# A change to a kernel

A Trainium2 kernel in raw Bass. Each change is traced through the code before it is run; then its result is given, and at the end why.

## The inputs

From the reference program:

~~~python
kernel_name = 'mk_adj_preln_d2_adj_r2_643c5d'
_drawn_inputs = setup_inputs
def setup_inputs(seed: int=0):
    np.random.seed(seed)
    _w = jnp.asarray
    def _rec_inputs():
        import jax
        import jax.numpy as jnp
        _gk = jax.random.key(seed)
        x = -0.000929 + 1 * jax.random.normal(jax.random.fold_in(_gk, 1), (4096, 128), jnp.float32)
        _w = (1.0 + jnp.arange(4096, dtype=jnp.float32)) ** (-0.5)
        _w = _w / _w.mean()
        _pij = jnp.clip(0.00195312 * _w[:, None] * _w[None, :], 0.0, 1.0)
        _a = jax.random.uniform(jax.random.fold_in(_gk, 2), (4096, 4096)) < _pij
        _a = jnp.logical_or(_a, jnp.eye(4096, dtype=bool))
        _af = _a.astype(jnp.float32)
        _af = _af * jax.random.uniform(jax.random.fold_in(_gk, 3), (4096, 4096), jnp.float32, 0.05, 1)
        adj = _af
        return (x, adj)
    x, adj = _rec_inputs()
    def _L0_gnn_setup():
        import jax, jax.numpy as jnp
        import numpy as np
        N, E, D = (4096, 4096, 128)
        key = jax.random.key(seed)
        k1, k2 = jax.random.split(key)
        X = jax.random.normal(k1, (N, D), dtype=jnp.float32)
        H = jax.random.uniform(k2, (N, E), dtype=jnp.float32)
        return {'X': X, 'H': H}
    _L0_gnn_all = _L0_gnn_setup()
    _L0_gnn_in = {k: v for k, v in _L0_gnn_all.items() if k in ()}
    del _L0_gnn_all
    def _L1_gnn_setup():
        import jax, jax.numpy as jnp
        import numpy as np
        N = 8192
        U = 128
        AVG_DEGREE = 32
        key = jax.random.key(seed)
        kx, ka, kw = jax.random.split(key, 3)
        x = jax.random.normal(kx, (N, U), dtype=jnp.float32)
        adj = (jax.random.uniform(ka, (N, N)) < AVG_DEGREE / N).astype(jnp.float32)
        W = jax.random.normal(kw, (U, U), dtype=jnp.float32) * 0.05
        b = jnp.zeros((U,), dtype=jnp.float32)
        return {'x': x, 'adj': adj, 'W': W, 'b': b}
    _L1_gnn_all = _L1_gnn_setup()
    _L1_gnn_in = {k: v for k, v in _L1_gnn_all.items() if k in ('W', 'b')}
    del _L1_gnn_all
    return {'x': x, 'adj': adj, 'L1_gnn_W': _L1_gnn_in['W'], 'L1_gnn_b': _L1_gnn_in['b']}
def setup_inputs(seed=0):
    import zlib
    import numpy as np
    out = dict(_drawn_inputs(seed))
    spreads = {'L1_gnn_b': (0.0, 0.1)}
    factors = {}
    for name, (base, spread) in spreads.items():
        noise = np.random.default_rng([zlib.crc32(name.encode()), seed]).standard_normal(out[name].shape)
        drawn = base * np.exp(spread * noise) if base else spread * noise
        out[name] = jnp.asarray(drawn.astype(out[name].dtype))
    for name, factor in factors.items():
        out[name] = (out[name] * factor).astype(out[name].dtype)
    return out
~~~

## The kernel

This version passes the check below.

~~~python
import concourse.bass as bass
from concourse import mybir
from contextlib import ExitStack
P = 128
N = 4096
NT = N // P
EPS = 1e-5
FLT_MAX = 3.4028234663852886e38
SLAB = 256
SC = SLAB // P
RG = 8
NG = NT // RG
NS = N // SLAB
ITEMS = NS * NG
UNITS = 2
UT = RG // UNITS
RAW = 3
TRING = 6
LAG = 5
BODY = 12
TURNS = (ITEMS - NG) // BODY
POOL_UNITS = {(0, 1), (2, 1)}
HC = 2
GT = 4
N3G = NT // GT
SB = 32
QUARTERS = 4
QC = N // QUARTERS
BC = QC // (P // SB)
UC = 2
W3 = NT // UC
WQ = W3 // QUARTERS
TURNED3 = 8
RING3 = 4
GROUP = GT * P
EARLY3 = 2
WHOLE3 = (1, 4, 7, 9, 12, 14)
SP_BLOCKS = (0, 1)
ACT_BLOCKS = (2, 3)
def build(nc, x_in, adj, w_in, b_in, out):
    f32, f32r = mybir.dt.float32, mybir.dt.float32r
    ALU, ACT, AX = mybir.AluOpType, mybir.ActivationFunctionType, mybir.AxisListType
    x_tiles = x_in.rearrange("(t p) d -> p t d", p=P)
    out_tiles = out.rearrange("(t p) d -> p t d", p=P)
    adj_tiles = adj.rearrange("(t p) c -> p t c", p=P)
    adj_blocks = adj.rearrange("(t p) c -> p t c", p=SB)
    ctx = ExitStack()
    with ctx:
        def sb(name, shape, dt=f32, into=ctx):
            return into.enter_context(nc.sbuf_tensor(name, shape, dt))
        def ps(name, shape):
            return ctx.enter_context(nc.psum_tensor(name, shape, f32))
        def sem(name):
            return ctx.enter_context(nc.semaphore(name))
        x = sb("x", [P, NT, P])
        f_hi = sb("f_hi", [P, NT, P], f32r)
        f_lo = sb("f_lo", [P, NT, P], f32r)
        n1T = sb("n1T", [P, N])
        ident = sb("ident", [P, P])
        w = sb("w", [P, P])
        bias = sb("bias", [P, P])
        h2_hi = sb("h2_hi", [P, SC, P], f32r)
        h2_lo = sb("h2_lo", [P, SC, P], f32r)
        msgT = sb("msgT", [P, SLAB])
        u = sb("u", [P, 2, HC, P])
        degp = sb("degp", [P, BODY // NG, SC, NG])
        deg = sb("deg", [P, 5, SC])
        stats = sb("stats", [P, RG, 6])
        mv = sb("mv", [P, HC, 2])
        norm = sb("norm", [P, 4, HC])
        consts = sb("consts", [P, 3])
        mv0 = msgT[:, 0:2 * NT].rearrange("p (t two) -> p t two", two=2)
        norm0 = msgT[:, 2 * NT:6 * NT].rearrange("p (n t) -> p n t", n=4)
        h_rows = n1T[:, :].rearrange("p (t d) -> p t d", d=P)
        UNIT = RG * P
        sweep1, sweep2 = ExitStack(), ExitStack()
        at_hi = sb("at_hi", [P, TRING * SC, UNIT], f32r, into=sweep1)
        at_lo = sb("at_lo", [P, TRING * SC, UNIT], f32r, into=sweep1)
        raw = sb("raw", [P, RAW, RG, SLAB], into=sweep1)
        a_hi = sb("a_hi", [P, UNITS, UT, SLAB], f32r, into=sweep1)
        a_lo = sb("a_lo", [P, UNITS, UT, SLAB], f32r, into=sweep1)
        sweep1.close()
        raw3 = {n: sb(f"raw3_{n}", [P, GROUP // SB, BC], into=sweep2) for n in (2, 3)}
        at3_hi = sb("at3_hi", [P, RING3, UC, GROUP], f32r, into=sweep2)
        turned = {n: sb(f"turned{n}", [P, UC, GROUP], into=sweep2) for n in range(2, TURNED3)}
        tail = sb("tail", [P, 3, GROUP], into=sweep2)
        spare = sb("spare", [P, GROUP], into=sweep2)
        at3_lo = sb("at3_lo", [P, RING3, UC, GROUP], f32r, into=sweep2)
        for n in (0, 1):
            raw3[n] = sb(f"raw3_{n}", [P, GROUP // SB, BC], into=sweep2)
        for n in (0, 1):
            turned[n] = sb(f"turned{n}", [P, UC, GROUP], into=sweep2)
        sweep2.close()
        t_ps = ps("t_ps", [P, 2, RG * P])
        p1_ps = ps("p1_ps", [P, 512])
        m_ps = ps("m_ps", [P, 512])
        p2_ps = ps("p2_ps", [P, 2, 512])
        x_loaded = [sem(f"x_loaded{n}") for n in range(4)]
        consts_ready = sem("consts_ready")
        pool_const = sem("pool_const")
        raw_loaded = [sem(f"raw_loaded{n}") for n in range(RAW)]
        a_hi_ready = sem("a_hi_ready")
        a_lo_dve = sem("a_lo_dve")
        a_lo_pool = sem("a_lo_pool")
        p1_done = sem("p1_done")
        t_done = sem("t_done")
        at_hi_ready = sem("at_hi_ready")
        at_lo_ready = sem("at_lo_ready")
        p2_done = sem("p2_done")
        n1_summed = sem("n1_summed")
        msgT_copied = sem("msgT_copied")
        msg_turned = sem("msg_turned")
        norm_ready = sem("norm_ready")
        u_ready = sem("u_ready")
        mv_ready = sem("mv_ready")
        pool_step = sem("pool_step")
        h_hi_ready = sem("h_hi_ready")
        h_ready = sem("h_ready")
        n1_zeroed = sem("n1_zeroed")
        h2_ready = sem("h2_ready")
        dve_step = sem("dve_step")
        act_step = sem("act_step")
        xw_done = sem("xw_done")
        z_ready = sem("z_ready")
        silu_done = sem("silu_done")
        x1_ready = sem("x1_ready")
        raw3_loaded = [sem(f"raw3_loaded{n}") for n in range(QUARTERS)]
        t3_done = sem("t3_done")
        at3_hi_ready = sem("at3_hi_ready")
        at3_lo_ready = sem("at3_lo_ready")
        m3_done = sem("m3_done")
        n2_copied = sem("n2_copied")
        y_ready = sem("y_ready")
        y_out = [sem("w_in_y_out"), sem("b_in_y_out")]
        block = ctx.enter_context(nc.Block())
        def per_item(i, j, rate, extra=0):
            return i * (BODY * rate) + (rate * j + extra)
        def slab_of(i, j):
            return i * (BODY // NG) + j // NG
        def lo_count(i, j, last_u, pool):
            def mine(g, n):
                return ((g, n) in POOL_UNITS) == pool
            per_slab = sum(mine(g, n) for g in range(NG) for n in range(UNITS))
            here = sum(mine(g, n) for g in range(NG) for n in range(UNITS)
                       if (g, n) <= (j % NG, last_u))
            return i * (per_slab * (BODY // NG)) + (per_slab * (j // NG) + here)
        def wait(eng, s, value):
            if not (isinstance(value, int) and value <= 0):
                eng.wait_ge(s, value)
        def wait_lo(eng, i, j, n):
            if (j % NG, n) in POOL_UNITS:
                eng.wait_ge(a_lo_pool, lo_count(i, j, n, True))
            else:
                eng.wait_ge(a_lo_dve, lo_count(i, j, n, False))
        def first_sweep(eng, item):
            for j in range(NG):
                item(0, j)
            with eng.Fori(0, TURNS) as i:
                for j in range(NG, NG + BODY):
                    item(i, j)
        def split_count(g, j):
            return g * (W3 - len(WHOLE3)) + sum(n <= j and n not in WHOLE3 for n in range(W3))
        def turned_free(eng, g, j):
            if isinstance(g, int) and g * W3 + j < TURNED3:
                return
            back = (j - TURNED3) % W3
            if back in WHOLE3:
                eng.wait_ge(m3_done, g * W3 + (j - TURNED3 + 1))
            else:
                used = split_count(g, j - TURNED3) if j >= TURNED3 else split_count(g - 1, back)
                eng.wait_ge(at3_lo_ready, used)
        def load3(eng, g, q, b):
            eng.dma_start(raw3[q][b * SB:(b + 1) * SB],
                          adj_blocks[:, bass.ds(g * (GROUP // SB), GROUP // SB),
                                     q * QC + b * BC:q * QC + (b + 1) * BC]).then_inc(raw3_loaded[q], 16)
        def second_sweep(eng, group):
            group(0, 0, True)
            with eng.Fori(1, N3G - 2, 2) as g:
                group(g, 1, False)
                group(g + 1, 0, False)
            group(N3G - 1, 1, False)
        def a_lo_unit(eng, i, j, n, done):
            eng.wait_ge(a_hi_ready, per_item(i, j, UNITS, n + 1))
            src = raw[:, j % RAW, n * UT:(n + 1) * UT, :]
            eng.tensor_tensor(a_lo[:, n], src, a_hi[:, n].bitcast(f32), ALU.subtract).then_inc(done, 1)
        @block.sync
        def _(sp):
            def load(i, j):
                if j >= RAW:
                    sp.wait_ge(p1_done, per_item(i, j - RAW, UNITS, UNITS))
                g = j % NG
                sp.dma_start(raw[:, j % RAW],
                             adj_tiles[:, g * RG:(g + 1) * RG, bass.ds(slab_of(i, j) * SLAB, SLAB)])\
                  .then_inc(raw_loaded[j % RAW], 16)
            for j in range(NG):
                rows = slice(j * RG, (j + 1) * RG)
                sp.dma_start(x[:, rows], x_tiles[:, rows]).then_inc(x_loaded[j], 16)
                if j < RAW:
                    load(0, j)
            load(0, RAW)
            with sp.Fori(0, TURNS) as i:
                for j in range(NG, NG + BODY):
                    load(i, j)
            def group(g, parity, first):
                for q in range(QUARTERS):
                    if first:
                        sp.wait_ge(*[(p1_done, ITEMS * UNITS), (p1_done, ITEMS * UNITS),
                                     (p2_done, 61 + 3), (p2_done, 63 + 3)][q])
                    else:
                        sp.wait_ge(t3_done, g * W3 + WQ * (q + 1 - QUARTERS))
                    for b in SP_BLOCKS:
                        load3(sp, g, q, b)
            second_sweep(sp, group)
        @block.tensor
        def _(pe):
            def three(out_ap, hi_w, lo_w, hi_m, lo_m, start, stop):
                pe.matmul(out_ap, hi_w, hi_m, start=start, stop=False)
                pe.matmul(out_ap, hi_w, lo_m, start=False, stop=False)
                return pe.matmul(out_ap, lo_w, hi_m, start=False, stop=stop)
            def transposes(i, j):
                pe.wait_ge(raw_loaded[j % RAW], i * (16 * BODY // RAW) + 16 * (j // RAW + 1))
                for c in range(SC):
                    if j > 0:
                        pe.wait_ge(at_lo_ready, per_item(i, j, SC, SC + c - 1))
                    for t in range(RG):
                        mm = pe.transpose(t_ps[:, c, t * P:(t + 1) * P],
                                          raw[:, j % RAW, t, c * P:(c + 1) * P], ident[:, :])
                    mm.then_inc(t_done, 1)
            def turn_message(i, j):
                pe.wait_ge(msgT_copied, slab_of(i, j))
                for c in range(SC):
                    mm = pe.transpose(m_ps[:, c * P:(c + 1) * P], msgT[:, c * P:(c + 1) * P], ident[:, :])
                mm.then_inc(msg_turned, 1)
            def p1(i, j):
                if j % NG == 0:
                    wait(pe, msgT_copied, slab_of(i, j))
                for n in range(UNITS):
                    if j < NG and isinstance(i, int):
                        pe.wait_ge(h_ready, j * UNITS + n + 1)
                    pe.wait_ge(a_hi_ready, per_item(i, j, UNITS, n + 1))
                    wait_lo(pe, i, j, n)
                    for t in range(UT):
                        r = (j % NG) * RG + n * UT + t
                        mm = three(p1_ps[:, 0:SLAB], f_hi[:, r], f_lo[:, r], a_hi[:, n, t], a_lo[:, n, t],
                                   r == 0, r == NT - 1)
                    mm.then_inc(p1_done, 1)
            def p2(i, j, run, dst=p2_ps, back=1):
                pe.wait_ge(h2_ready, slab_of(i, j) + 2)
                pe.wait_ge(at_lo_ready, per_item(i, j, SC, 2 * SC))
                pe.wait_ge(n1_summed, run + 2 - back)
                halves = dst if dst is p2_ps else dst.rearrange("p (h n) -> p h n", h=2)
                for half in range(2):
                    cols = slice(half * 512, (half + 1) * 512)
                    for c in range(SC):
                        slot = (j % TRING) * SC + c
                        mm = three(halves[:, half], h2_hi[:, c], h2_lo[:, c],
                                   at_hi[:, slot, cols], at_lo[:, slot, cols], c == 0, c == SC - 1)
                mm.then_inc(p2_done, 1)
            pe.wait_ge(consts_ready, 1)
            for j in range(NG):
                transposes(0, j)
                p1(0, j)
            with pe.Fori(0, TURNS) as i:
                for j in range(NG, NG + BODY):
                    transposes(i, j)
                    if j % NG == 0:
                        turn_message(i, j)
                    p1(i, j)
                    p2(i, j - LAG, per_item(i, j, 1, -NG))
            def features_w(dst, nodes, done):
                for t in range(GT):
                    mm = pe.matmul(dst[:, t * P:(t + 1) * P], nodes(t), w[:, :], start=True, stop=True)
                mm.then_inc(done, 1)
            def xw(e):
                pe.wait_ge(n1_summed, ITEMS - 1 + e // 2)
                wait(pe, z_ready, e - 1)
                features_w([p1_ps, m_ps][e % 2], lambda t: n1T[:, (e * GT + t) * P:(e * GT + t + 1) * P], xw_done)
            def m3(g, parity, j, first):
                if first:
                    pe.wait_ge(x1_ready, j // 2 + 1)
                acc, start, stop = p2_ps[:, parity, :], j == 0, j == W3 - 1
                if j in WHOLE3:
                    pe.wait_ge(t3_done, g * W3 + (j + 1))
                    for c in range(UC):
                        mm = pe.matmul(acc, n1T[:, (UC * j + c) * P:(UC * j + c + 1) * P],
                                       turned[j % TURNED3][:, c], start=False, stop=False)
                else:
                    pe.wait_ge(at3_hi_ready, split_count(g, j))
                    for c in range(UC):
                        pe.matmul(acc, f_hi[:, UC * j + c], at3_hi[:, j % RING3, c],
                                  start=start and c == 0, stop=False)
                        pe.matmul(acc, f_lo[:, UC * j + c], at3_hi[:, j % RING3, c], start=False, stop=False)
                    pe.wait_ge(at3_lo_ready, split_count(g, j))
                    for c in range(UC):
                        mm = pe.matmul(acc, f_hi[:, UC * j + c], at3_lo[:, j % RING3, c],
                                       start=False, stop=stop and c == UC - 1)
                mm.then_inc(m3_done, 1)
            def xw3(g):
                pe.wait_ge(n2_copied, g + 1)
                pe.wait_ge(z_ready, g + 8)
                features_w(p1_ps, lambda t: tail[:, 0, t * P:(t + 1) * P], xw_done)
            pe.wait_ge(y_out[0], 16)
            turn_message(0, ITEMS)
            p2(0, ITEMS - LAG, ITEMS - NG)
            pe.wait_ge(at_lo_ready, (ITEMS + 1) * SC)
            for g in range(NG):
                p2(0, ITEMS - NG + g, ITEMS - NG + 1 + g, dst=[t_ps[:, 0, :], p2_ps][g % 2], back=2)
                if g >= 1:
                    xw(2 * g - 2)
                    xw(2 * g - 1)
            xw(6)
            xw(7)
            def group(g, parity, first):
                for j in range(W3):
                    m3(g, parity, j, first)
                    if j == 2 and not first:
                        xw3(g - 1)
            second_sweep(pe, group)
            xw3(N3G - 1)
        @block.scalar
        def _(act):
            act.dma_start(w[:, :], w_in).then_inc(y_out[0], 16)
            act.dma_start(bias[:, :], b_in.rearrange("(a d) -> a d", a=1).to_broadcast([P, P])).then_inc(y_out[1], 16)
            def relu(src, dst, hi, scale_shift):
                for t in range(HC):
                    for to in (dst,) if hi is None else (dst, hi):
                        ins = act.activation(to[:, t], src[:, t], ACT.Relu, bias=scale_shift[:, 3, t:t + 1],
                                             scale=scale_shift[:, 2, t:t + 1])
                ins.then_inc(u_ready, 1)
            def head(n):
                act.wait_ge(norm_ready, n * HC // RG + 1)
                tiles = slice(n * HC, (n + 1) * HC)
                relu(x[:, tiles], h_rows[:, tiles], None, norm0[:, :, tiles])
            def item(i, j):
                act.wait_ge(raw_loaded[j % RAW], i * (16 * BODY // RAW) + 16 * (j // RAW + 1))
                for n in range(UNITS):
                    wait(act, p1_done, per_item(i, j, UNITS, n + 1 - UNITS))
                    act.activation(a_hi[:, n], raw[:, j % RAW, n * UT:(n + 1) * UT, :], ACT.Copy)\
                       .then_inc(a_hi_ready, 1)
                if j % NG == 1 and j > NG:
                    slab_relu(slab_of(i, j), per_item(i, j - 1, 1, -NG + 2))
                if j == 0:
                    for n in range(RG // HC):
                        head(n)
                if j >= NG:
                    act.wait_ge(p2_done, per_item(i, j, 1, -NG + 1))
                for c in range(SC):
                    act.wait_ge(t_done, per_item(i, j, SC, c + 1))
                    act.activation(at_hi[:, (j % TRING) * SC + c, :], t_ps[:, c, :], ACT.Copy,
                                   accum_out=degp[:, (j // NG) % (BODY // NG), c, j % NG:j % NG + 1])\
                       .then_inc(at_hi_ready, 1)
                if j < NG - 1:
                    for n in range((j + 1) * RG // HC, (j + 2) * RG // HC):
                        head(n)
                if j % NG == NG - 1:
                    act.wait_ge(p1_done, per_item(i, j, UNITS, UNITS))
                    wait(act, msg_turned, slab_of(i, j))
                    act.activation(msgT[:, :], p1_ps[:, 0:SLAB], ACT.Copy).then_inc(msgT_copied, 1)
            def slab_relu(s, p2_before):
                act.wait_ge(norm_ready, s + NG)
                act.wait_ge(h2_ready, s)
                act.wait_ge(p2_done, p2_before)
                relu(u[:, 1], u[:, 0], h2_hi, norm)
            first_sweep(act, item)
            slab_relu(NS, ITEMS - NG + 2)
            act.wait_ge(p1_done, ITEMS * UNITS)
            def x1_hi(e):
                act.wait_ge(z_ready, e + 1)
                z = n1T[:, e * GROUP:(e + 1) * GROUP]
                act.activation(z, z, ACT.Silu).then_inc(act_step, 1)
                act.wait_ge(act_step, e + 1)
                act.activation(f_hi[:, e * GT:(e + 1) * GT], z.rearrange("p (t d) -> p t d", d=P), ACT.Copy)\
                   .then_inc(silu_done, 1)
            def hi3(g, j):
                if j in WHOLE3:
                    return
                act.wait_ge(t3_done, g * W3 + (j + 1))
                if not (isinstance(g, int) and g * W3 + j < RING3):
                    act.wait_ge(m3_done, g * W3 + (j - RING3 + 1))
                act.activation(at3_hi[:, j % RING3], turned[j % TURNED3][:, :, :], ACT.Copy)\
                   .then_inc(at3_hi_ready, 1)
            def loads(g, q):
                for b in ACT_BLOCKS:
                    load3(act, g, q, b)
            loads(0, 0)
            loads(0, 1)
            for e in range(4):
                x1_hi(e)
                if e % 2 == 1:
                    act.wait_ge(p2_done, 63 + e)
                    loads(0, 2 + e // 2)
            for j in range(EARLY3):
                hi3(0, j)
            for e in range(4, 8):
                x1_hi(e)
            def group(g, parity, first):
                for j in range(EARLY3 if first else 0, W3):
                    hi3(g, j)
                    if j % WQ == 0 and j > 0 and not (isinstance(g, int) and g == N3G - 1):
                        loads(g + 1, j // WQ - 1)
                    elif j == 0:
                        loads(g, QUARTERS - 1)
                    if j == 2 and not first:
                        copy_n2(g - 1, 1 - parity)
                    if j == 8 and not first:
                        silu3(g - 1, 1 - parity)
                    if j == 12 and not first:
                        store(g - 1, 1 - parity)
            def store(g, parity):
                act.wait_ge(y_ready, g + 1)
                act.dma_start(out_tiles[:, bass.ds(g * GT, GT), :],
                              tail[:, 1 + parity].rearrange("p (t d) -> p t d", d=P)).then_inc(y_out[parity], 16)
            def copy_n2(g, parity):
                act.wait_ge(m3_done, (g + 1) * W3)
                act.wait_ge(p2_done, 63 + 3)
                act.wait_ge(xw_done, g + 8)
                act.activation(tail[:, 0], p2_ps[:, parity, :], ACT.Copy).then_inc(n2_copied, 1)
            def silu3(g, parity):
                act.wait_ge(z_ready, g + 9)
                z = tail[:, 1 + parity]
                act.activation(z, z, ACT.Silu).then_inc(silu_done, 1)
            second_sweep(act, group)
            copy_n2(N3G - 1, 1)
            silu3(N3G - 1, 1)
            store(N3G - 1, 1)
            for stores in y_out:
                act.wait_ge(stores, 16 * (N3G // 2 + 1))
        SLAB_STEPS = 7
        HEAD_STEPS = NG
        @block.vector
        def _(dve):
            def chained(base):
                count = [0]
                def step(ins, between=lambda: None):
                    count[0] += 1
                    ins.then_inc(dve_step, 1)
                    between()
                    dve.wait_ge(dve_step, base + count[0])
                return step, count
            def statistics(step, src, dst, n):
                for t in range(n):
                    ins = dve.bn_stats(stats[:, t, :], src[:, t])
                step(ins)
                for t in range(n):
                    ins = dve.bn_aggr(dst[:, t, :], stats[:, t, :])
                ins.then_inc(mv_ready, 1)
            head_step, head_count = chained(0)
            def head_statistics(b):
                dve.wait_ge(x_loaded[b], 16)
                wait(dve, mv_ready, b)
                tiles = slice(b * RG, (b + 1) * RG)
                statistics(head_step, x[:, tiles], mv0[:, tiles], RG)
            def head_split(n):
                dve.wait_ge(u_ready, (n + 1) * UT // HC)
                tiles = slice(n * UT, (n + 1) * UT)
                dve.tensor_copy(f_hi[:, tiles], h_rows[:, tiles]).then_inc(h_hi_ready, 1)
            def slab_norm(i, j, work):
                s = slab_of(i, j)
                turn = (j // NG - 1) % (BODY // NG)
                chain, count = chained((s - 1) * SLAB_STEPS + HEAD_STEPS)
                def step(ins, n=None):
                    chain(ins, (lambda: work(n)) if n is not None else lambda: None)
                dve.wait_ge(at_hi_ready, per_item(i, j, SC))
                dve.wait_ge(u_ready, s - 1 + NT // HC)
                total, inv, clamped, finite, inv_deg = (deg[:, n, :] for n in range(5))
                step(dve.tensor_reduce(total, degp[:, turn], AX.X, ALU.add), 0)
                step(dve.reciprocal(inv, total), 1)
                step(dve.tensor_scalar(clamped, inv, -FLT_MAX, FLT_MAX, ALU.max, ALU.min), 2)
                step(dve.tensor_tensor(finite, inv, clamped, ALU.is_equal), 3)
                step(dve.tensor_tensor(inv_deg, clamped, finite, ALU.mult), 4)
                dve.wait_ge(msg_turned, s)
                for c in range(SC):
                    row = x[:, bass.ds((s - 1) * SC + c, 1), :]
                    ins = dve.scalar_tensor_tensor(
                        out=u[:, 1, c:c + 1, :], in0=m_ps[:, c * P:(c + 1) * P].rearrange("p (a d) -> p a d", a=1),
                        scalar=inv_deg[:, c:c + 1], in1=row, op0=ALU.mult, op1=ALU.add)
                step(ins)
                for c in range(SC):
                    ins = dve.bn_stats(stats[:, c, :], u[:, 1, c])
                step(ins)
                dve.tensor_scalar(x[:, bass.ds((s - 1) * SC, SC), :], u[:, 1], 1.0, None, ALU.mult)
                for c in range(SC):
                    ins = dve.bn_aggr(mv[:, c, :], stats[:, c, :])
                ins.then_inc(mv_ready, 1)
                assert count[0] == SLAB_STEPS
            def sum_n1(j, run, src=None):
                dve.wait_ge(p2_done, run + 1)
                g = (j - 6) % NG
                rows = n1T[:, g * QC:(g + 1) * QC].rearrange("p (m b c) -> p b m c", b=P // SB, c=SB)
                new = p2_ps[:, :, :].rearrange("p h n -> p (h n)") if src is None else src
                new = new.rearrange("p (b m c) -> p b m c", b=P // SB, c=SB)
                dve.tensor_tensor(rows, new, rows, ALU.add)\
                   .then_inc(n1_summed, 1)
            def item(i, j):
                if j == NG - 1:
                    dve.memset(p2_ps[:, :, :], 0.0).then_inc(p2_done, 1)
                if j == 0:
                    head_statistics(0)
                if j < NG - 1:
                    head_statistics(j + 1)
                def work(n):
                    if n < UNITS and (j % NG, n) not in POOL_UNITS:
                        a_lo_unit(dve, i, j, n, a_lo_dve)
                    if n == UNITS and j == 0:
                        for unit in range(UNITS):
                            head_split(unit)
                    if n == UNITS and j >= NG:
                        sum_n1(j, per_item(i, j, 1, -NG))
                    if n > UNITS:
                        c = n - UNITS - 1
                        slot = (j % TRING) * SC + c
                        dve.wait_ge(at_hi_ready, per_item(i, j, SC, c + 1))
                        dve.tensor_tensor(at_lo[:, slot, :], t_ps[:, c, :], at_hi[:, slot, :].bitcast(f32),
                                          ALU.subtract).then_inc(at_lo_ready, 1)
                if j % NG == 0 and j > 0:
                    slab_norm(i, j, work)
                else:
                    for n in range(UNITS + 1 + SC):
                        work(n)
                if j < NG - 1:
                    for n in range(UNITS):
                        head_split((j + 1) * UNITS + n)
                if j == NG - 1:
                    dve.wait_ge(n1_zeroed, NG)
            first_sweep(dve, item)
            slab_norm(0, ITEMS, lambda n: None)
            dve.wait_ge(y_out[1], 16)
            sum_n1(ITEMS, ITEMS - NG)
            sum_n1(ITEMS + 1, ITEMS - NG + 1)
            def add_bias(src, dst, done):
                four = "p (t d) -> p t d"
                dve.tensor_tensor(dst.rearrange(four, d=P), src.rearrange(four, d=P),
                                  bias[:, :].rearrange("p (a d) -> p a d", a=1).to_broadcast([P, GT, P]),
                                  ALU.add).then_inc(done, 1)
            def turn3(g, j):
                if j % WQ == 0:
                    dve.wait_ge(raw3_loaded[j // WQ], (g + 1) * 16 * (P // SB))
                if isinstance(g, int) and g == 0 and j == 2:
                    dve.wait_ge(p2_done, 63 + 3)
                turned_free(dve, g, j)
                m = (j % WQ) * UC
                src = raw3[j // WQ][:, :, m * SB:(m + UC) * SB].rearrange("p t (m c) -> p m t c", c=SB)
                dst = turned[j % TURNED3][:, :, :].rearrange("p m (t r) -> p m t r", r=SB)
                dve.transpose(dst, src).then_inc(t3_done, 1)
            for g in range(NG):
                sum_n1(ITEMS + 2 + g, ITEMS - NG + 2 + g, [t_ps[:, 0, :], None][g % 2])
                if g == NG - 2:
                    for j in range(EARLY3):
                        turn3(0, j)
                for e in (2 * g, 2 * g + 1):
                    dve.wait_ge(xw_done, e + 1)
                    add_bias([p1_ps, m_ps][e % 2][:, :], n1T[:, e * GROUP:(e + 1) * GROUP], z_ready)
            def group(g, parity, first):
                for j in range(EARLY3 if first else 0, W3):
                    turn3(g, j)
                    if j == 8 and not first:
                        bias3(g - 1, 1 - parity)
                    if j == 12 and not first:
                        residual(g - 1, 1 - parity)
            def bias3(g, parity):
                dve.wait_ge(xw_done, g + 9)
                dve.wait_ge(y_out[parity], g * 8 + (16 - 8 * parity))
                add_bias(p1_ps[:, :], tail[:, 1 + parity], z_ready)
            def residual(g, parity):
                dve.wait_ge(silu_done, g + 9)
                y = tail[:, 1 + parity].rearrange("p (t d) -> p t d", d=P)
                dve.tensor_tensor(y, y, x[:, bass.ds(g * GT, GT), :], ALU.add).then_inc(y_ready, 1)
            second_sweep(dve, group)
            bias3(N3G - 1, 1)
            residual(N3G - 1, 1)
        @block.gpsimd
        def _(pool):
            for n, value in enumerate((EPS, -1.0, -0.5)):
                pool.memset(consts[:, n:n + 1], value)
            pool.memset(ident[:, :], 0.0).then_inc(pool_const, 1)
            pool.wait_ge(pool_const, 1)
            pool.affine_select(out=ident[:, :], in_=ident[:, :], compare_op=ALU.not_equal, fill=1.0,
                               base=0, pattern=[[-1, P]], channel_multiplier=1).then_inc(consts_ready, 1)
            pool.memset(h2_hi[:, :, :].bitcast(f32), 0.0)
            pool.memset(h2_lo[:, :, :].bitcast(f32), 0.0).then_inc(at_lo_ready, SC)
            last = (TRING - 1) * SC
            pool.memset(at_hi[:, last:last + SC, :].bitcast(f32), 0.0)
            pool.memset(at_lo[:, last:last + SC, :].bitcast(f32), 0.0).then_inc(h2_ready, 1)
            def zeros(j):
                pool.wait_ge(h_ready, (j + 1) * UNITS)
                pool.memset(n1T[:, j * QC:(j + 1) * QC], 0.0).then_inc(n1_zeroed, 1)
            def scale_shift(stat, dst, n, before):
                eps, minus, power = (consts[:, m:m + 1].to_broadcast([P, n]) for m in range(3))
                pool.tensor_tensor(dst[:, 0], stat[:, :, 1], eps, ALU.add)
                pool.tensor_tensor(dst[:, 1], stat[:, :, 0], minus, ALU.mult).then_inc(pool_step, 1)
                pool.wait_ge(pool_step, before + 1)
                pool.tensor_tensor(dst[:, 2], dst[:, 0], power, ALU.pow).then_inc(pool_step, 1)
                pool.wait_ge(pool_step, before + 2)
                pool.tensor_tensor(dst[:, 3], dst[:, 1], dst[:, 2], ALU.mult).then_inc(norm_ready, 1)
            def head(b):
                pool.wait_ge(mv_ready, b + 1)
                tiles = slice(b * RG, (b + 1) * RG)
                scale_shift(mv0[:, tiles], norm0[:, :, tiles], RG, 2 * b)
            def head_lo(n):
                pool.wait_ge(h_hi_ready, n + 1)
                tiles = slice(n * UT, (n + 1) * UT)
                pool.tensor_tensor(f_lo[:, tiles], h_rows[:, tiles], f_hi[:, tiles].bitcast(f32),
                                   ALU.subtract).then_inc(h_ready, 1)
            def split_h2(i, j):
                s = slab_of(i, j)
                pool.wait_ge(mv_ready, s + NG)
                scale_shift(mv, norm, HC, (NG + s - 1) * 2)
                pool.wait_ge(u_ready, s + NT // HC)
                pool.tensor_tensor(h2_lo[:, :, :], u[:, 0], h2_hi[:, :, :].bitcast(f32), ALU.subtract)\
                    .then_inc(h2_ready, 1)
            def item(i, j):
                if j == 0:
                    head(0)
                if j < NG - 1:
                    head(j + 1)
                for n in range(UNITS):
                    if (j % NG, n) in POOL_UNITS:
                        a_lo_unit(pool, i, j, n, a_lo_pool)
                    if j == 0:
                        head_lo(n)
                if j < NG - 1:
                    for n in range(UNITS):
                        head_lo((j + 1) * UNITS + n)
                if j < NG:
                    zeros(j)
                if j % NG == 0 and j > 0:
                    split_h2(i, j)
            first_sweep(pool, item)
            split_h2(0, ITEMS)
            def x1_lo(e):
                pool.wait_ge(silu_done, e + 1)
                at = slice(e * GT, (e + 1) * GT)
                pool.tensor_tensor(f_lo[:, at], n1T[:, e * GROUP:(e + 1) * GROUP].rearrange("p (t d) -> p t d", d=P),
                                   f_hi[:, at].bitcast(f32), ALU.subtract).then_inc(x1_ready, 1)
            def lo3(g, j):
                if j not in WHOLE3:
                    pool.wait_ge(at3_hi_ready, split_count(g, j))
                    if not (isinstance(g, int) and g * W3 + j < RING3):
                        pool.wait_ge(m3_done, g * W3 + (j - RING3 + 1))
                    pool.tensor_tensor(at3_lo[:, j % RING3], turned[j % TURNED3][:, :, :],
                                       at3_hi[:, j % RING3].bitcast(f32), ALU.subtract).then_inc(at3_lo_ready, 1)
            for e in range(4):
                x1_lo(e)
            for j in range(EARLY3):
                lo3(0, j)
            for e in range(4, 8):
                x1_lo(e)
            def group(g, parity, first):
                for j in range(EARLY3 if first else 0, W3):
                    lo3(g, j)
            second_sweep(pool, group)
_INS = ["x", "adj", "L1_gnn_W", "L1_gnn_b"]
def kernel(**inputs):
    import numpy as _np
    import concourse.bacc as _bacc
    from concourse import mybir as _mybir
    from concourse.bass_utils import run_bass_kernel_spmd as _run
    nc = _bacc.Bacc("TRN2", target_bir_lowering=False, num_devices=1)
    arrays, args = {}, []
    for name in _INS:
        a = _np.ascontiguousarray(inputs[name])
        arrays[f"in_{name}_dram"] = a
        args.append(nc.dram_tensor(f"in_{name}_dram", a.shape, _mybir.dt.from_np(a.dtype), kind="ExternalInput").ap())
    args.append(nc.dram_tensor("out_dram", (N, P), _mybir.dt.float32, kind="ExternalOutput").ap())
    build(nc, *args)
    r = _run(nc, [arrays], core_ids=[0])
    return r.results[0]["out_dram"]
~~~

## The check

Each version is built for the chip and then run in the instruction-level simulator with its race detector on. The run must end, and the outputs must be finite and agree with the reference within bounds. A version can fail by a data race, a semaphore race, a deadlock, NaN or inf, wrong values, a read of memory that it has not written, or a refusal by the build. The simulator fills memory that was never written with NaN and refuses most reads of bytes that still belong to an earlier tile.

## Change 1, to the kernel above

~~~diff
--- before.py
+++ after.py
@@ -30,11 +30,9 @@
 UC = 2
 W3 = NT // UC
 WQ = W3 // QUARTERS
-TURNED3 = 8
-RING3 = 4
+TURNED3 = 16
 GROUP = GT * P
 EARLY3 = 2
-WHOLE3 = (1, 4, 7, 9, 12, 14)
 SP_BLOCKS = (0, 1)
 ACT_BLOCKS = (2, 3)
 def build(nc, x_in, adj, w_in, b_in, out):
@@ -81,11 +79,10 @@
         a_lo = sb("a_lo", [P, UNITS, UT, SLAB], f32r, into=sweep1)
         sweep1.close()
         raw3 = {n: sb(f"raw3_{n}", [P, GROUP // SB, BC], into=sweep2) for n in (2, 3)}
-        at3_hi = sb("at3_hi", [P, RING3, UC, GROUP], f32r, into=sweep2)
-        turned = {n: sb(f"turned{n}", [P, UC, GROUP], into=sweep2) for n in range(2, TURNED3)}
+        turned = {n: sb(f"turned{n}", [P, UC, GROUP], into=sweep2) for n in range(2, 12)}
         tail = sb("tail", [P, 3, GROUP], into=sweep2)
         spare = sb("spare", [P, GROUP], into=sweep2)
-        at3_lo = sb("at3_lo", [P, RING3, UC, GROUP], f32r, into=sweep2)
+        turned.update({n: sb(f"turned{n}", [P, UC, GROUP], into=sweep2) for n in range(12, TURNED3)})
         for n in (0, 1):
             raw3[n] = sb(f"raw3_{n}", [P, GROUP // SB, BC], into=sweep2)
         for n in (0, 1):
@@ -119,15 +116,11 @@
         n1_zeroed = sem("n1_zeroed")
         h2_ready = sem("h2_ready")
         dve_step = sem("dve_step")
-        act_step = sem("act_step")
         xw_done = sem("xw_done")
         z_ready = sem("z_ready")
         silu_done = sem("silu_done")
-        x1_ready = sem("x1_ready")
         raw3_loaded = [sem(f"raw3_loaded{n}") for n in range(QUARTERS)]
         t3_done = sem("t3_done")
-        at3_hi_ready = sem("at3_hi_ready")
-        at3_lo_ready = sem("at3_lo_ready")
         m3_done = sem("m3_done")
         n2_copied = sem("n2_copied")
         y_ready = sem("y_ready")
@@ -158,17 +151,9 @@
             with eng.Fori(0, TURNS) as i:
                 for j in range(NG, NG + BODY):
                     item(i, j)
-        def split_count(g, j):
-            return g * (W3 - len(WHOLE3)) + sum(n <= j and n not in WHOLE3 for n in range(W3))
         def turned_free(eng, g, j):
-            if isinstance(g, int) and g * W3 + j < TURNED3:
-                return
-            back = (j - TURNED3) % W3
-            if back in WHOLE3:
+            if not (isinstance(g, int) and g * W3 + j < TURNED3):
                 eng.wait_ge(m3_done, g * W3 + (j - TURNED3 + 1))
-            else:
-                used = split_count(g, j - TURNED3) if j >= TURNED3 else split_count(g - 1, back)
-                eng.wait_ge(at3_lo_ready, used)
         def load3(eng, g, q, b):
             eng.dma_start(raw3[q][b * SB:(b + 1) * SB],
                           adj_blocks[:, bass.ds(g * (GROUP // SB), GROUP // SB),
@@ -277,23 +262,12 @@
                 features_w([p1_ps, m_ps][e % 2], lambda t: n1T[:, (e * GT + t) * P:(e * GT + t + 1) * P], xw_done)
             def m3(g, parity, j, first):
                 if first:
-                    pe.wait_ge(x1_ready, j // 2 + 1)
+                    pe.wait_ge(silu_done, j // 2 + 1)
                 acc, start, stop = p2_ps[:, parity, :], j == 0, j == W3 - 1
-                if j in WHOLE3:
-                    pe.wait_ge(t3_done, g * W3 + (j + 1))
-                    for c in range(UC):
-                        mm = pe.matmul(acc, n1T[:, (UC * j + c) * P:(UC * j + c + 1) * P],
-                                       turned[j % TURNED3][:, c], start=False, stop=False)
-                else:
-                    pe.wait_ge(at3_hi_ready, split_count(g, j))
-                    for c in range(UC):
-                        pe.matmul(acc, f_hi[:, UC * j + c], at3_hi[:, j % RING3, c],
-                                  start=start and c == 0, stop=False)
-                        pe.matmul(acc, f_lo[:, UC * j + c], at3_hi[:, j % RING3, c], start=False, stop=False)
-                    pe.wait_ge(at3_lo_ready, split_count(g, j))
-                    for c in range(UC):
-                        mm = pe.matmul(acc, f_hi[:, UC * j + c], at3_lo[:, j % RING3, c],
-                                       start=False, stop=stop and c == UC - 1)
+                pe.wait_ge(t3_done, g * W3 + (j + 1))
+                for c in range(UC):
+                    mm = pe.matmul(acc, n1T[:, (UC * j + c) * P:(UC * j + c + 1) * P], turned[j % TURNED3][:, c],
+                                   start=start and c == 0, stop=stop and c == UC - 1)
                 mm.then_inc(m3_done, 1)
             def xw3(g):
                 pe.wait_ge(n2_copied, g + 1)
@@ -364,41 +338,27 @@
             first_sweep(act, item)
             slab_relu(NS, ITEMS - NG + 2)
             act.wait_ge(p1_done, ITEMS * UNITS)
-            def x1_hi(e):
+            def x1(e):
                 act.wait_ge(z_ready, e + 1)
                 z = n1T[:, e * GROUP:(e + 1) * GROUP]
-                act.activation(z, z, ACT.Silu).then_inc(act_step, 1)
-                act.wait_ge(act_step, e + 1)
-                act.activation(f_hi[:, e * GT:(e + 1) * GT], z.rearrange("p (t d) -> p t d", d=P), ACT.Copy)\
-                   .then_inc(silu_done, 1)
-            def hi3(g, j):
-                if j in WHOLE3:
-                    return
-                act.wait_ge(t3_done, g * W3 + (j + 1))
-                if not (isinstance(g, int) and g * W3 + j < RING3):
-                    act.wait_ge(m3_done, g * W3 + (j - RING3 + 1))
-                act.activation(at3_hi[:, j % RING3], turned[j % TURNED3][:, :, :], ACT.Copy)\
-                   .then_inc(at3_hi_ready, 1)
+                act.activation(z, z, ACT.Silu).then_inc(silu_done, 1)
             def loads(g, q):
                 for b in ACT_BLOCKS:
                     load3(act, g, q, b)
             loads(0, 0)
             loads(0, 1)
-            for e in range(4):
-                x1_hi(e)
-                if e % 2 == 1:
+            for e in range(8):
+                x1(e)
+                if e < 4 and e % 2 == 1:
                     act.wait_ge(p2_done, 63 + e)
                     loads(0, 2 + e // 2)
-            for j in range(EARLY3):
-                hi3(0, j)
-            for e in range(4, 8):
-                x1_hi(e)
             def group(g, parity, first):
                 for j in range(EARLY3 if first else 0, W3):
-                    hi3(g, j)
                     if j % WQ == 0 and j > 0 and not (isinstance(g, int) and g == N3G - 1):
+                        act.wait_ge(t3_done, g * W3 + j)
                         loads(g + 1, j // WQ - 1)
                     elif j == 0:
+                        act.wait_ge(t3_done, g * W3)
                         loads(g, QUARTERS - 1)
                     if j == 2 and not first:
                         copy_n2(g - 1, 1 - parity)
@@ -627,28 +587,6 @@
                     split_h2(i, j)
             first_sweep(pool, item)
             split_h2(0, ITEMS)
-            def x1_lo(e):
-                pool.wait_ge(silu_done, e + 1)
-                at = slice(e * GT, (e + 1) * GT)
-                pool.tensor_tensor(f_lo[:, at], n1T[:, e * GROUP:(e + 1) * GROUP].rearrange("p (t d) -> p t d", d=P),
-                                   f_hi[:, at].bitcast(f32), ALU.subtract).then_inc(x1_ready, 1)
-            def lo3(g, j):
-                if j not in WHOLE3:
-                    pool.wait_ge(at3_hi_ready, split_count(g, j))
-                    if not (isinstance(g, int) and g * W3 + j < RING3):
-                        pool.wait_ge(m3_done, g * W3 + (j - RING3 + 1))
-                    pool.tensor_tensor(at3_lo[:, j % RING3], turned[j % TURNED3][:, :, :],
-                                       at3_hi[:, j % RING3].bitcast(f32), ALU.subtract).then_inc(at3_lo_ready, 1)
-            for e in range(4):
-                x1_lo(e)
-            for j in range(EARLY3):
-                lo3(0, j)
-            for e in range(4, 8):
-                x1_lo(e)
-            def group(g, parity, first):
-                for j in range(EARLY3 if first else 0, W3):
-                    lo3(g, j)
-            second_sweep(pool, group)
 _INS = ["x", "adj", "L1_gnn_W", "L1_gnn_b"]
 def kernel(**inputs):
     import numpy as _np
~~~

### Trace

1. Hunks in order.
   - Constants: `TURNED3` goes from 8 to 16; `RING3` and `WHOLE3` go.
   - Sweep-2 SBUF: `at3_hi` and `at3_lo` go; `turned` 2..11 and then 12..15 take their places.
   - Semaphores `act_step`, `x1_ready`, `at3_hi_ready`, `at3_lo_ready` go.
   - `split_count` goes; `turned_free`, where it waits, always waits on `m3_done`.
   - `m3`: one fp32 path from `n1T` and `turned`, gated by `silu_done` and `t3_done`, into `p2_ps[:, parity]`.
   - ACT: `x1_hi` becomes `x1`, `hi3` goes, and two `t3_done` waits precede `loads`.
   - Pool: `x1_lo`, `lo3` and its second sweep go.

2. Do leftover names survive? `RING3` and `WHOLE3` were used in `split_count`, `turned_free`, `m3`, `hi3`, `lo3` and the `at3` allocations, all gone or rewritten. `act_step` was used only in `x1_hi`. `EARLY3` remains for ACT and DVE. Every remaining name is defined.

3. Space, in bytes per partition. Sweep 1: `at_hi` 0–49152, `at_lo` 49152–98304, `raw` 98304–122880, `a_hi` to 131072, `a_lo` to 139264.
   New sweep 2: `raw3_2`, `raw3_3` 0–32768; `turned2..11` (10 × 4096) 32768–73728; `tail` to 79872; `spare` to 81920; `turned12..15` to 98304; `raw3_0`, `raw3_1` to 131072; `turned0`, `turned1` to 139264. The old order also ended at 139264, so growth is zero and `tail` and all four `raw3` keep their addresses.

4. The new `turned` slots alias sweep-1 data. Does a write land before the last read? `turned2..5` cover `at_hi` slots 8–11, `turned6..11` cover `at_lo` slots 0–5, and `turned12..15` cover `at_lo` slots 8–11. The last reader is `p2`.
   `p2_done` is 1 after the DVE memset and 2 after the dummy item −1, so item k gives k+3 and item 63 gives 66. `turn3(0, 2)` does `dve.wait_ge(p2_done, 63 + 3)`, and DVE issues every later slot after it. Matmuls complete in program order, so 66 covers every earlier `p2`. The ACT and DVE writers of those slots were themselves awaited by `p2` through `at_lo_ready`. `turned0` and `turned1` overlay `a_lo`; their `turn3` waits for `raw3_loaded[0]` at 64, whose loads wait for `p1_done` 128. No aliasing hazard remains.

5. Slot reuse. With 16 slots, `turn3(g, j)` overwrites what `m3(g-1, j)` read. `turned_free` waits `m3_done >= g*16 + j - 15`. For g=1, j=0 that is 1, exactly `m3(0,0)`; for g=1, j=15 it is 16; for g=7, j=15 it is 112. The increment sits on the last matmul of the tile. ACT and Pool no longer read `turned`, so PE is the only reader to be waited for.

6. The data side of `m3`. Tile j waits `t3_done >= g*16+j+1`, which is exactly its own transpose. In group 0 it waits `silu_done >= j//2 + 1`. `x1(e)` increments to e+1 and covers node tiles 4e..4e+3, while tile j uses 2j and 2j+1, so e = j//2; j=15 needs 8. Later groups follow on the same in-order PE queue. `silu3` takes the count to 9 and up from ACT only, and `residual` waits g+9, which still matches. `silu_done` now sits on the Silu itself, so completion of the in-place write is what is signalled.

7. `x1` rewrites `n1T` in place. Who else touches that stretch? `xw(e)` reads it, `add_bias` overwrites it after `xw_done` e+1, and `x1` waits `z_ready` e+1. `sum_n1` for g writes quarter g before its z blocks; later sums write other quarters. The chain closes without the removed Pool steps.

8. Accumulation flags. j=0, c=0 now starts the group and j=15, c=1 stops it. The PSUM page says that a first matmul clears the bits over its whole bank and then overwrites; one group owns each 512-column bank, so nothing else loses bits. Operands are fp32 stationary [128,128] and moving [128,512] from SBUF, as in the former WHOLE3 branch. Full fp32 replaces the split, so precision should not suffer.

9. Is `p2_ps` free when `m3(0,0)` starts? Sums bring `n1_summed` to 60 in the loop, 62 after two more, and 66 after g=3. `xw(6)` waits 63+3 = 66 before any group, so DVE's last read of `p2_ps` is past. For g≥2 the bank was read by `copy_n2(g-2)`; `xw3(g-2)`, inside group g−1, waits `n2_copied` g−1 before `m3(g,0)`. Bank collisions are excluded by these waits.

10. ACT's loads lost the protection of `hi3`. At j=4, `loads(g+1, 0)` needs tiles 0..3 of group g turned: `t3_done >= g*16+4`. j=8 and j=12 do likewise for quarters 1 and 2. At j=0, `loads(g, 3)` waits g*16, meaning all of group g−1. Group 0 begins at j=2 and skips the j=0 load, since `loads(0, 3)` was issued after e=3 behind `p2_done` 66. `raw3_2` waits `p2_done` 64, item 61, and covers `at_hi` slots 0–3 (items 60, 61). For the semaphore, next-group increments to `raw3_loaded[q]` come only after DVE passed its wait and turned the quarter, so they cannot meet an older wait.

11. Deadlock, middle group g=3. ACT: j=0 waits `t3_done` 48 and loads quarter 3. j=2 `copy_n2(2)` waits `m3_done` 48 and `xw_done` 10 from `xw3(1)`. DVE's j=0..8 need `m3_done` 33..41 and quarters 0..2, loaded in group 2; then `bias3(2)` waits `xw_done` 11. PE issues `xw3(2)` after `m3(3,2)`, which DVE has fed, and waits `n2_copied` 3 and `z_ready` 10, met by `bias3(1)`. ACT's j=8 needs `t3_done` 56, reached before `bias3`; then `silu3(2)` waits for `bias3(2)`. `residual` at DVE j=12 follows `silu3`, then `store(2)`. DVE j=12 needs quarter 3, issued at ACT j=0. No cycle.
    Final group 7: the j>0 loads are skipped, `loads(7,3)` runs, and the final stores reach 16*5 = 80 on each `y_out`.

12. Start-up: DVE's early `turn3(0,0)` and `(0,1)` in g=2 need only `raw3_loaded[0]`; ACT issued `loads(0,0)` before any `x1`. Dropping early `hi3` removes waits on ACT and adds none. Pool simply ends after `split_h2`, and no engine waits on a Pool semaphore from the second sweep.

13. Weighing: no fault was met. The riskiest new access is DVE writing `turned2..15` over `at_hi` and `at_lo`; `dve.wait_ge(p2_done, 63 + 3)` closes it, with `turned_free` closing reuse. The forecast is a pass.

Verdict before the run: it passes the check (chance of passing: 92 in 100).

### Result

The version passed the check. It also gave the right result on a Trainium2 chip.

## Why change 1 passed

A near version failed with a data race:

~~~text
RaceCondition: Single-core race (core 0)
WRITE(raw3_0) without proper synchronization with prior op READ(raw3_0) which is DVE instruction #566, but this WRITE is only synchronized with DVE instructions through #565. The current op is SDMA packets on HWDGE queue of Activation (qActDynamicHW) engines 0,1,2,3,4,5,6,7,8,9,10,11,12,13,14,15 (#10 on engine 0).
Prior Instruction I-2965 : DVE StreamTranspose wait:S[p2_done]>=66 out=[dt.float32@turned2_set:[[1024, 128], [1, 1024]]] in=[dt.float32@raw3_0_set+128:[[4096, 128], [32, 2], [256, 16], [1, 32]]]  update:S[t3_done]++1
[cut]
~~~

From that version to this one:

~~~diff
--- before.py
+++ after.py
@@ -31,6 +31,5 @@
 W3 = NT // UC
 WQ = W3 // QUARTERS
-TURNED3 = 8
-RING3 = 4
+TURNED3 = 16
 GROUP = GT * P
 EARLY3 = 2
@@ -81,9 +80,8 @@
         sweep1.close()
         raw3 = {n: sb(f"raw3_{n}", [P, GROUP // SB, BC], into=sweep2) for n in (2, 3)}
-        at3_hi = sb("at3_hi", [P, RING3, UC, GROUP], f32r, into=sweep2)
-        turned = {n: sb(f"turned{n}", [P, UC, GROUP], into=sweep2) for n in range(2, TURNED3)}
+        turned = {n: sb(f"turned{n}", [P, UC, GROUP], into=sweep2) for n in range(2, 12)}
         tail = sb("tail", [P, 3, GROUP], into=sweep2)
         spare = sb("spare", [P, GROUP], into=sweep2)
-        at3_lo = sb("at3_lo", [P, RING3, UC, GROUP], f32r, into=sweep2)
+        turned.update({n: sb(f"turned{n}", [P, UC, GROUP], into=sweep2) for n in range(12, TURNED3)})
         for n in (0, 1):
             raw3[n] = sb(f"raw3_{n}", [P, GROUP // SB, BC], into=sweep2)
@@ -358,6 +356,8 @@
                 for j in range(EARLY3 if first else 0, W3):
                     if j % WQ == 0 and j > 0 and not (isinstance(g, int) and g == N3G - 1):
+                        act.wait_ge(t3_done, g * W3 + j)
                         loads(g + 1, j // WQ - 1)
                     elif j == 0:
+                        act.wait_ge(t3_done, g * W3)
                         loads(g, QUARTERS - 1)
                     if j == 2 and not first:
~~~

It could most easily have broken where ACT reloads `raw3`. With `hi3` gone, ACT's group loop no longer follows the transposes by itself. `act.wait_ge(t3_done, g * W3 + j)` before `loads(g + 1, j // WQ - 1)`, and `act.wait_ge(t3_done, g * W3)` before `loads(g, QUARTERS - 1)`, keep it right.

The near version lacks both waits. Its message names a DMA from Activation's queue writing `raw3_0` against a DVE read from `raw3_0_set+128` into `turned2`: `turn3(0, 2)`, where m = 4 and 4 × 32 = 128. In group 0, ACT's last tie to DVE was `z_ready` 8 in `x1(7)`; the `add_bias` behind it is likely #565, the instruction just before #566. At j = 4 the new wait asks for 4, so tiles 0 to 3 must have been turned.

In the kernel before the change `hi3` did this: `hi3(0, 3)` waited for `t3_done` 4, as tile 4 is in `WHOLE3`.

The rule comes from the message: a write needs synchronization with the prior read. The DMA page says that semaphore waits happen on the issuing sequencer before dispatch, so a wait ahead of the load orders it. The near version on a chip: not run.

The trace in hindsight. Step 10 decided it: ACT's loads "lost the protection of `hi3`", and the two new `t3_done` waits replace it, with 4 at j = 4 of group 0. The recount agrees: 139264 bytes in both layouts, `p2_done` 66 for item 63, `m3_done` 33 to 41 for j = 0 to 8 of group 3, and 80 on each `y_out`. Step 13 ranked the `turned` slots over `at_hi` and `at_lo` as riskiest, while the near version broke at the loads that step 10 had already closed. The result settles, in the simulator and on the chip run, the aliasing, the PSUM handover and the freedom from deadlock.

To carry over. When a change removes an engine's compute step, list the waits that went with it, and check that each DMA this engine still issues into a reused buffer waits for that buffer's last reader.
